# Separate operand storage for the final batch's last graph product in a hand-synchronised two-layer GNN kernel

A Trainium2 kernel in raw Bass, reviewed for correctness before it was run.

## The reference

~~~python
import numpy as np
import jax
import jax.numpy as jnp
def _softmax(x, axis=-1):
    return jax.nn.softmax(x, axis=axis)
def _gelu(x):
    return jax.nn.gelu(x, approximate=True)
def _silu(x):
    return jax.nn.silu(x)
def _sigmoid(x):
    return jax.nn.sigmoid(x)
def _layernorm(x, axis=-1, eps=1e-05):
    m = jnp.mean(x, axis=axis, keepdims=True)
    v = jnp.var(x, axis=axis, keepdims=True)
    return (x - m) / jnp.sqrt(v + eps)
def _scatter_add(tgt, idx, src, axis=0):
    return tgt.at[idx].add(src)
def _segment_sum(src, seg, n):
    return jax.ops.segment_sum(src, seg, n)
kernel_name = 'mk_adj_resnorm_d2_adj_r2_34768e'
def setup_inputs(seed: int=0):
    np.random.seed(seed)
    _w = jnp.asarray
    def _rec_inputs():
        import jax
        import jax.numpy as jnp
        _gk = jax.random.key(seed)
        x = -0.0003929 + 0.9999 * jax.random.normal(jax.random.fold_in(_gk, 1), (16, 512, 256), jnp.float32)
        _w = (1.0 + jnp.arange(512, dtype=jnp.float32)) ** (-0.5)
        _w = _w / _w.mean()
        _pij = jnp.clip(0.00390625 * _w[:, None] * _w[None, :], 0.0, 1.0)
        _a = jax.random.uniform(jax.random.fold_in(_gk, 2), (16, 512, 512)) < _pij
        _a = jnp.logical_or(_a, jnp.eye(512, dtype=bool))
        _af = _a.astype(jnp.float32)
        _af = _af * jax.random.uniform(jax.random.fold_in(_gk, 3), (16, 512, 512), jnp.float32, 0.05, 1)
        adj = _af
        return (x, adj)
    x, adj = _rec_inputs()
    def _L0_gnn_setup():
        import jax, jax.numpy as jnp
        import numpy as np
        B, N, C_IN, C_OUT = (8, 2048, 256, 256)
        key = jax.random.key(seed)
        k1, k2, k3, k4 = jax.random.split(key, 4)
        node_features = jax.random.normal(k1, (B, N, C_IN), dtype=jnp.float32)
        adj_matrix = jax.random.uniform(k2, (B, N, N), dtype=jnp.float32)
        W = jax.random.normal(k3, (C_IN, C_OUT), dtype=jnp.float32) / np.sqrt(C_IN)
        b = jax.random.normal(k4, (C_OUT,), dtype=jnp.float32) * 0.01
        return {'node_features': node_features, 'adj_matrix': adj_matrix, 'W': W, 'b': b}
    _L0_gnn_all = _L0_gnn_setup()
    _L0_gnn_in = {k: v for k, v in _L0_gnn_all.items() if k in ('W', 'b')}
    del _L0_gnn_all
    def _L1_gnn_setup():
        import jax, jax.numpy as jnp
        import numpy as np
        B, N, F_IN, F_HID, F_OUT = (32, 512, 256, 256, 256)
        def _gcn_layer(x, adj, W, b):
            support = jnp.einsum('bnf,fh->bnh', x, W)
            return jnp.einsum('bnm,bmh->bnh', adj, support) + b
        key = jax.random.key(seed)
        ks = jax.random.split(key, 8)
        def xavier(k, fan_in, fan_out):
            bound = float(np.sqrt(6.0 / (fan_in + fan_out)))
            return jax.random.uniform(k, (fan_in, fan_out), jnp.float32, -bound, bound)
        return {'batch_graph': jax.random.normal(ks[0], (B, N, F_IN), jnp.float32), 'adj': jax.random.uniform(ks[1], (B, N, N), jnp.float32), 'W1': xavier(ks[2], F_IN, F_HID), 'b1': jnp.zeros((F_HID,), jnp.float32), 'W2': xavier(ks[3], F_HID, F_HID), 'b2': jnp.zeros((F_HID,), jnp.float32), 'W3': xavier(ks[4], F_HID, F_OUT), 'b3': jnp.zeros((F_OUT,), jnp.float32)}
    _L1_gnn_all = _L1_gnn_setup()
    _L1_gnn_in = {k: v for k, v in _L1_gnn_all.items() if k in ('W1', 'b1', 'W2', 'b2', 'W3', 'b3')}
    del _L1_gnn_all
    return {'x': x, 'adj': adj, 'L0_gnn_W': _L0_gnn_in['W'], 'L0_gnn_b': _L0_gnn_in['b'], 'L1_gnn_W1': _L1_gnn_in['W1'], 'L1_gnn_b1': _L1_gnn_in['b1'], 'L1_gnn_W2': _L1_gnn_in['W2'], 'L1_gnn_b2': _L1_gnn_in['b2'], 'L1_gnn_W3': _L1_gnn_in['W3'], 'L1_gnn_b3': _L1_gnn_in['b3']}
def reference(x, adj, L0_gnn_W, L0_gnn_b, L1_gnn_W1, L1_gnn_b1, L1_gnn_W2, L1_gnn_b2, L1_gnn_W3, L1_gnn_b3):
    import jax
    import jax.numpy as jnp
    def _L0_gnn_ref(node_features, adj_matrix, W, b):
        import jax, jax.numpy as jnp
        import numpy as np
        B, N, C_IN, C_OUT = (8, 2048, 256, 256)
        num_neighbours = adj_matrix.sum(axis=-1, keepdims=True)
        h = jnp.einsum('bni,io->bno', node_features, W) + b
        h = jnp.einsum('bnm,bmo->bno', adj_matrix, h)
        return h / num_neighbours
    def _L1_gnn_ref(batch_graph, adj, W1, b1, W2, b2, W3, b3):
        import jax, jax.numpy as jnp
        import numpy as np
        B, N, F_IN, F_HID, F_OUT = (32, 512, 256, 256, 256)
        def _gcn_layer(x, adj, W, b):
            support = jnp.einsum('bnf,fh->bnh', x, W)
            return jnp.einsum('bnm,bmh->bnh', adj, support) + b
        x = jax.nn.relu(_gcn_layer(batch_graph, adj, W1, b1))
        x = jax.nn.relu(_gcn_layer(x, adj, W2, b2))
        out = _gcn_layer(x, adj, W3, b3)
        return out
    x = _layernorm(x + _L0_gnn_ref(x, adj, L0_gnn_W, L0_gnn_b), axis=-1)
    x = _layernorm(x + _L1_gnn_ref(x, adj, L1_gnn_W1, L1_gnn_b1, L1_gnn_W2, L1_gnn_b2, L1_gnn_W3, L1_gnn_b3), axis=-1)
    return x
_drawn_inputs = setup_inputs
def setup_inputs(seed=0):
    import zlib
    import numpy as np
    out = dict(_drawn_inputs(seed))
    spreads = {'L1_gnn_b1': (0.0, 0.1), 'L1_gnn_b2': (0.0, 0.1), 'L1_gnn_b3': (0.0, 0.1)}
    factors = {'L0_gnn_b': 4.781}
    for name, (base, spread) in spreads.items():
        noise = np.random.default_rng([zlib.crc32(name.encode()), seed]).standard_normal(out[name].shape)
        drawn = base * np.exp(spread * noise) if base else spread * noise
        out[name] = jnp.asarray(drawn.astype(out[name].dtype))
    for name, factor in factors.items():
        out[name] = (out[name] * factor).astype(out[name].dtype)
    return out
~~~

## The kernel before

This version failed with a data race:

~~~text
RaceCondition: Single-core race (core 0)
WRITE(s3_hi) without proper synchronization with prior op READ(s3_hi) which is PE instruction #3609, but this WRITE is only synchronized with PE instructions through #3597.
Prior Instruction I-1943 :  PE Matmult out=[dt.float32@bank_a3_set:[[512, 128], [1, 256]]] in=[dt.float32r@s3_hi_set:[[1024, 128], [1, 256]], dt.float32r@adj_lo_set+4480:[[6144, 128], [1, 128]]] start_tensor_calc=False stop_tensor_calc=False tile_size=(128, 128) tile_position=(0, 0) 
Current Instruction I-2648 : ACT Activation wait:S[p6_done]>=61 out=[dt.float32r@s3_hi_set:[[1024, 128], [1, 256]]] in=[dt.float32@bank_b0_set:[[512, 128], [1, 256]], 0, 1, 0] func=ActivationFunctionType.Copy  update:S[s3_hi_ready]++1
~~~

~~~python
from contextlib import ExitStack
import concourse.bass as bass
from concourse import mybir
ALU = mybir.AluOpType
ACT = mybir.ActivationFunctionType
F32 = mybir.dt.float32
F32R = mybir.dt.float32r
P = 128
RING = 3
DMA = 16
EPS = 1e-5
ONES = 2
H_ROW = 288
WARM = 18
def build(nc, xT, x, adjT, adj, w0, w1, w2, w3, b0, b1, b2, b3, out):
    NB = x.shape[0]
    T = x.shape[2]
    F = x.shape[3]
    KF = F // P
    N = T * P
    TURNS = (NB - 1) // RING
    assert NB == TURNS * RING + 1
    with ExitStack() as ctx:
        def sb(name, shape, dt):
            return ctx.enter_context(nc.sbuf_tensor(name, shape, dt))
        def sem(name):
            return ctx.enter_context(nc.semaphore(name))
        xT_raw = sb("xT_raw", [P, T, F], F32)
        x_raw = sb("x_raw", [P, T, F], F32)
        adj_raw = sb("adj_raw", [P, T, N], F32)
        adj_rows = sb("adj_rows", [P, T, N], F32)
        w_raw = sb("w_raw", [P, 4, KF, F], F32)
        b0_all = sb("b0_all", [P, F], F32)
        b3_all = sb("b3_all", [P, F], F32)
        b1_col = sb("b1_col", [P, KF], F32)
        b2_col = sb("b2_col", [P, KF], F32)
        zeros = sb("zeros", [P, F], F32R)
        eps_col = sb("eps_col", [P, 1], F32)
        sqrt_eps = sb("sqrt_eps", [P, 1], F32)
        def pair(name, shape):
            return sb(name + "_hi", shape, F32R), sb(name + "_lo", shape, F32R)
        w_hi, w_lo = pair("w", [P, 4, KF, F])
        adj_hi, adj_lo = pair("adj", [P, RING, T, N])
        x1_hi, x1_lo = pair("x1", [P, T, F])
        s2_hi, s2_lo = pair("s2", [P, T, F])
        inv_rows = sb("inv_rows", [P, T], F32)
        std1 = sb("std1", [P, T], F32)
        xT_hi, xT_lo = pair("xT", [P, T, F])
        g_hi, g_lo = pair("g", [P, KF, N])
        x2_hi, x2_lo = pair("x2", [P, KF, N])
        x3_hi, x3_lo = pair("x3", [P, KF, N])
        s3_hi, s3_lo = pair("s3", [P, T, F])
        h_hi, h_lo = pair("h", [P, T, H_ROW])
        xb = sb("xb", [P, T, F], F32)
        v1 = sb("v1", [P, T, F], F32)
        x1 = sb("x1", [P, T, F], F32)
        x1b = sb("x1b", [P, RING, T, F], F32)
        v2 = sb("v2", [P, T, F], F32)
        y = sb("y", [P, T, F], F32)
        rows = sb("rows", [P, T], F32)
        stats1 = sb("stats1", [P, T, 6], F32)
        stats2 = sb("stats2", [P, T, 6], F32)
        moments1 = sb("moments1", [P, T, 2], F32)
        moments2 = sb("moments2", [P, T, 2], F32)
        std2 = sb("std2", [P, T], F32)
        rstd1 = sb("rstd1", [P, T], F32)
        rstd2 = sb("rstd2", [P, T], F32)
        bank_b = [ctx.enter_context(nc.psum_tensor(f"bank_b{j}", [P, 512], F32)) for j in range(T)]
        bank_a = [ctx.enter_context(nc.psum_tensor(f"bank_a{j}", [P, 512], F32)) for j in range(T)]
        w_loaded = [sem(f"w{n}_loaded") for n in range(4)]
        b_loaded = [sem(f"b{n}_loaded") for n in range(4)]
        xT0_loaded = [sem(f"xT0_half{n}_loaded") for n in range(2)]
        xT_loaded = sem("xT_loaded")
        x_loaded = sem("x_loaded")
        adj_loaded = [sem(f"adj_half{n}_loaded") for n in range(2)]
        adj1_loaded = [sem(f"adj1_half{n}_loaded") for n in range(2)]
        adj0_even_split = sem("adj0_even_split")
        x1_loaded = sem("x1_loaded")
        y_last_ready = sem("y_last_ready")
        rows_loaded = sem("rows_loaded")
        rows_ready = sem("rows_ready")
        inv_rows_ready = sem("inv_rows_ready")
        stored = sem("stored")
        eps_set = sem("eps_set")
        zeros_set = sem("zeros_set")
        ones_set = sem("ones_set")
        w_hi_ready = sem("w_hi_ready")
        w_split = sem("w_split")
        w0_hi_ready = sem("w0_hi_ready")
        w0_split = sem("w0_split")
        xT_hi_ready = sem("xT_hi_ready")
        xT_split = sem("xT_split")
        adj_hi_ready = sem("adj_hi_ready")
        adj_split = sem("adj_split")
        xb_ready = sem("xb_ready")
        p0_done = sem("p0_done")
        p1_done = sem("p1_done")
        p2_done = sem("p2_done")
        p3_done = sem("p3_done")
        p4_done = sem("p4_done")
        p5_done = sem("p5_done")
        p6_done = sem("p6_done")
        p7_done = sem("p7_done")
        h_hi_ready = sem("h_hi_ready")
        h_split = sem("h_split")
        inv_ready = sem("inv_ready")
        v1_ready = sem("v1_ready")
        stats1_ready = sem("stats1_ready")
        moments1_ready = sem("moments1_ready")
        std1_ready = sem("std1_ready")
        rstd1_ready = sem("rstd1_ready")
        x1_ready = sem("x1_ready")
        x1b_ready = sem("x1b_ready")
        x1_hi_ready = sem("x1_hi_ready")
        x1_split = sem("x1_split")
        g_hi_ready = sem("g_hi_ready")
        g_split = sem("g_split")
        x2_hi_ready = sem("x2_hi_ready")
        x2_split = sem("x2_split")
        s2_hi_ready = sem("s2_hi_ready")
        s2_split = sem("s2_split")
        x3_hi_ready = sem("x3_hi_ready")
        x3_split = sem("x3_split")
        s3_hi_ready = sem("s3_hi_ready")
        s3_split = sem("s3_split")
        v2_ready = sem("v2_ready")
        stats2_ready = sem("stats2_ready")
        moments2_ready = sem("moments2_ready")
        std2_ready = sem("std2_ready")
        rstd2_ready = sem("rstd2_ready")
        y_ready = sem("y_ready")
        def at(batch, per, n):
            turn, r = batch
            return turn * (RING * per) + (r * per + n)
        def before(batch, n=1):
            return batch[0], batch[1] - n
        def slot(batch):
            return batch[1] % RING
        FIRST, LAST = (0, 0), (TURNS - 1, RING)
        second = before(FIRST, -1)
        def three_passes(pe, acc, st, mv, start, stop):
            pe.matmul(acc, st[0], mv[0], start=start, stop=False)
            pe.matmul(acc, st[0], mv[1], start=False, stop=False)
            return pe.matmul(acc, st[1], mv[0], start=False, stop=stop)
        adj1_raw = adj_rows
        xT1_raw, x1_raw = y, v2
        block = ctx.enter_context(nc.Block())
        @block.sync
        def _(sp):
            sp.sem_inc(stored, DMA)
            def half_of(half, n):
                return slice(half * n // 2, (half + 1) * n // 2)
            sp.sem_inc(rows_ready, 2 * T)
            sp.dma_start(w_raw[:, 0, :, :], w0).then_inc(w_loaded[0], DMA)
            for half in range(2):
                tiles = half_of(half, T)
                sp.dma_start(xT_raw[:, tiles, :], xT[0, :, tiles, :]).then_inc(xT0_loaded[half], DMA)
            sp.dma_start(x_raw[:, :, :], x[0]).then_inc(x_loaded, DMA)
            sp.dma_start(b0_all[:, :], b0.partition_broadcast(P)).then_inc(b_loaded[0], DMA)
            sp.dma_start(xT1_raw[:, :, :], xT[1]).then_inc(xT_loaded, DMA)
            sp.dma_start(w_raw[:, 1, :, :], w1).then_inc(w_loaded[1], DMA)
            sp.dma_start(x1_raw[:, :, :], x[1]).then_inc(x1_loaded, DMA)
            sp.dma_start(w_raw[:, 2, :, :], w2).then_inc(w_loaded[2], DMA)
            sp.dma_start(b1_col[:, :], b1).then_inc(b_loaded[1], DMA)
            sp.dma_start(b2_col[:, :], b2).then_inc(b_loaded[2], DMA)
            sp.dma_start(b3_all[:, :], b3.partition_broadcast(P)).then_inc(b_loaded[3], DMA)
            sp.dma_start(w_raw[:, 3, :, :], w3).then_inc(w_loaded[3], DMA)
            def load(i):
                for half in range(2):
                    tiles = half_of(half, T)
                    sp.wait_ge(adj_split, i * T + ((half + 1) * T // 2 - T))
                    sp.dma_start(adj_raw[:, tiles, :], adjT[i, :, tiles, :]).then_inc(adj_loaded[half], DMA)
                sp.wait_ge(xT_split, i * 2)
                sp.dma_start(xT_raw[:, :, :], xT[i]).then_inc(xT_loaded, DMA)
                sp.wait_ge(xb_ready, i * T)
                sp.dma_start(x_raw[:, :, :], x[i]).then_inc(x_loaded, DMA)
                sp.wait_ge(rows_ready, i * T)
                sp.dma_start(adj_rows[:, :, :], adj[i]).then_inc(rows_loaded, DMA)
            with sp.Fori(2, NB) as i:
                load(i)
                sp.wait_ge(y_ready, (i - 1) * T)
                sp.dma_start(out[i - 2], y[:, :, :]).then_inc(stored, DMA)
            sp.wait_ge(y_ready, (NB - 1) * T)
            sp.dma_start(out[NB - 2], y[:, :, :]).then_inc(stored, DMA)
            for j in range(T):
                if j < T - 1:
                    sp.wait_ge(y_last_ready, j + 1)
                else:
                    sp.wait_ge(y_ready, (NB - 1) * T + 1)
                sp.dma_start(out[NB - 1, :, j, :], y[:, j, :]).then_inc(stored, DMA)
            sp.wait_ge(stored, (1 + NB - 1 + T) * DMA)
        @block.tensor
        def _(pe):
            def xw_product(done, bank, st, n, ready):
                for j in range(T):
                    ready(j)
                    for k in range(KF):
                        mm = three_passes(pe, bank[j][:, 0:F], (st[0](k, j), st[1](k, j)),
                                          (w_hi[:, n, k, :], w_lo[:, n, k, :]), k == 0, k == KF - 1)
                    mm.then_inc(done, 1)
            def columns(t):
                return lambda k, j: t[:, k, j * P:(j + 1) * P]
            def features(t):
                return lambda k, j: t[:, j, k * P:(k + 1) * P]
            def p0(nxt, reader, read, banks=bank_b):
                def ready(j):
                    if j % (T // 2) == 0:
                        pe.wait_ge(xT_split, at(nxt, 2, j // (T // 2) + 1))
                    if reader is not None:
                        pe.wait_ge(reader, at(read, T, j + 1))
                xw_product(p0_done, banks, (features(xT_hi), features(xT_lo)), 0, ready)
            def warm_up():
                pe.wait_ge(zeros_set, 1)
                for _ in range(WARM):
                    pe.matmul(bank_a[T - 1][:, 0:F], zeros[:, 0:P], zeros[:, :], start=True, stop=True)
            def p0_first():
                for j in range(T):
                    half = j // (T // 2)
                    pe.wait_ge(xT_hi_ready, half + 1)
                    for k in range(KF):
                        pe.matmul(bank_b[j][:, 0:F], features(xT_hi)(k, j), w_hi[:, 0, k, :], start=k == 0, stop=False)
                    pe.wait_ge(w0_split, 1)
                    for k in range(KF):
                        pe.matmul(bank_b[j][:, 0:F], features(xT_hi)(k, j), w_lo[:, 0, k, :], start=False, stop=False)
                    pe.wait_ge(xT_split, half + 1)
                    for k in range(KF):
                        mm = pe.matmul(bank_b[j][:, 0:F], features(xT_lo)(k, j), w_hi[:, 0, k, :],
                                       start=False, stop=k == KF - 1)
                    mm.then_inc(p0_done, 1)
            def p1_first(tiles):
                for k in range(T):
                    pe.wait_ge(h_split, max(k + 1, len(tiles)))
                    if k % 2 == 0:
                        pe.wait_ge(adj0_even_split, k // 2 + 1)
                    else:
                        pe.wait_ge(adj_split, k + 1)
                    for j in tiles:
                        cols = slice(j * P, (j + 1) * P)
                        mm = three_passes(pe, bank_b[j][:, 0:F + ONES],
                                          (adj_hi[:, 0, k, cols], adj_lo[:, 0, k, cols]),
                                          (h_hi[:, k, 0:F + ONES], h_lo[:, k, 0:F + ONES]), k == 0, k == T - 1)
                        if k == T - 1:
                            mm.then_inc(p1_done, 1)
            def p2_first():
                for k in range(T):
                    pe.wait_ge(x1_split, k + 1)
                    for f in range(KF):
                        cols = slice(f * P, (f + 1) * P)
                        mm = three_passes(pe, bank_a[2 + f][:, :], (x1_hi[:, k, cols], x1_lo[:, k, cols]),
                                          (adj_hi[:, 0, k, :], adj_lo[:, 0, k, :]), k == 0, k == T - 1)
                        if k == T - 1:
                            mm.then_inc(p2_done, 1)
            def p1(new, tiles=range(T)):
                pe.wait_ge(h_split, at(new, T, T))
                pe.wait_ge(adj_split, at(new, T, T))
                s = slot(new)
                width = F + ONES if new is second else F
                for j in tiles:
                    if new is second:
                        pe.wait_ge(v1_ready, j + 1)
                    cols = slice(j * P, (j + 1) * P)
                    for k in range(T):
                        mm = three_passes(pe, bank_b[j][:, 0:width],
                                          (adj_hi[:, s, k, cols], adj_lo[:, s, k, cols]),
                                          (h_hi[:, k, 0:width], h_lo[:, k, 0:width]), k == 0, k == T - 1)
                    mm.then_inc(p1_done, 1)
            def adj_product_T(batch, done, banks, st, split):
                s = slot(batch)
                for f in range(KF):
                    cols = slice(f * P, (f + 1) * P)
                    for k in range(T):
                        if f == 0:
                            pe.wait_ge(split, at(batch, T, k + 1))
                        mm = three_passes(pe, banks[f][:, :], (st[0][:, k, cols], st[1][:, k, cols]),
                                          (adj_hi[:, s, k, :], adj_lo[:, s, k, :]), k == 0, k == T - 1)
                    mm.then_inc(done, 1)
            def p2(new):
                adj_product_T(new, p2_done, bank_a[2:4], (x1_hi, x1_lo), x1_split)
            def p3(new):
                pe.wait_ge(g_split, at(new, KF, KF))
                for f in range(KF):
                    cols = slice(f * P, (f + 1) * P)
                    for k in range(KF):
                        mm = three_passes(pe, bank_a[f][:, :], (w_hi[:, 1, k, cols], w_lo[:, 1, k, cols]),
                                          (g_hi[:, k, :], g_lo[:, k, :]), k == 0, k == KF - 1)
                    mm.then_inc(p3_done, 1)
            def p4(old):
                pe.wait_ge(x2_split, at(old, KF, KF))
                xw_product(p4_done, bank_a, (columns(x2_hi), columns(x2_lo)), 2, lambda j: None)
            def p5(old):
                adj_product_T(old, p5_done, bank_a[0:2], (s2_hi, s2_lo), s2_split)
            def p6(old, reader, read):
                pe.wait_ge(x3_split, at(old, KF, KF))
                xw_product(p6_done, bank_b, (columns(x3_hi), columns(x3_lo)), 3,
                           lambda j: pe.wait_ge(reader, at(read, T, j + 1)))
            def p6_last(old):
                for k in range(KF):
                    pe.wait_ge(x3_split, at(LAST, KF, k + 1))
                    for j in range(T):
                        cols = slice(j * P, (j + 1) * P)
                        if k == 0 and j < T // 2:
                            pe.wait_ge(v2_ready, at(old, T, j + 1))
                        mm = three_passes(pe, bank_b[j][:, 0:F], (x3_hi[:, k, cols], x3_lo[:, k, cols]),
                                          (w_hi[:, 3, k, :], w_lo[:, 3, k, :]), k == 0, k == KF - 1)
                        if k == KF - 1:
                            mm.then_inc(p6_done, 1)
            def p7(old, tiles=range(T), banks=bank_b):
                pe.wait_ge(s3_split, at(old, T, T))
                s = slot(old)
                for j in tiles:
                    cols = slice(j * P, (j + 1) * P)
                    for k in range(T):
                        mm = three_passes(pe, banks[j][:, 0:F],
                                          (adj_hi[:, s, k, cols], adj_lo[:, s, k, cols]),
                                          (s3_hi[:, k, :], s3_lo[:, k, :]), k == 0, k == T - 1)
                    mm.then_inc(p7_done, 1)
            def step(new):
                old, nxt = before(new), before(new, -1)
                p5(old)
                p2(new)
                p6(old, v1_ready, new)
                p3(new)
                p7(old)
                p0(nxt, v2_ready, old)
                p4(new)
                p1(nxt)
            warm_up()
            pe.wait_ge(w0_hi_ready, 1)
            p0_first()
            pe.wait_ge(ones_set, 2 * T)
            p1_first(range(0, T // 2))
            p1_first(range(T // 2, T))
            p0(second, None, None, bank_a)
            p1(second, range(0, 1))
            p2_first()
            p1(second, range(1, 2))
            pe.wait_ge(w_split, 1)
            p3(FIRST)
            p1(second, range(2, 3))
            pe.wait_ge(w_split, 3)
            p4(FIRST)
            p1(second, range(3, T))
            with pe.Fori(0, TURNS - 1) as turn:
                for r in range(1, RING + 1):
                    step((turn, r))
            for r in range(1, RING):
                step((TURNS - 1, r))
            old = before(LAST)
            p5(old)
            p2(LAST)
            p6(old, v1_ready, LAST)
            p3(LAST)
            p7(old, range(0, 2))
            p4(LAST)
            p5(LAST)
            p7(old, range(2, 3), bank_a)
            p6_last(old)
            p7(old, range(3, T), bank_a)
            p7(LAST)
        @block.scalar
        def _(act):
            def copy_hi(dst, src):
                return act.activation(dst, src, ACT.Copy)
            def split_w(n):
                act.wait_ge(w_loaded[n], DMA)
                copy_hi(w_hi[:, n, :, :], w_raw[:, n, :, :]).then_inc(w_hi_ready, 1)
            def split_xT(nxt, half):
                tiles = slice(half * T // 2, (half + 1) * T // 2)
                if nxt is FIRST:
                    act.wait_ge(xT0_loaded[half], DMA)
                else:
                    act.wait_ge(xT_loaded, at(nxt, DMA, 0))
                    act.wait_ge(p0_done, at(nxt, T, 0))
                raw = xT1_raw if nxt is second else xT_raw
                copy_hi(xT_hi[:, tiles, :], raw[:, tiles, :]).then_inc(xT_hi_ready, 1)
            def split_adj(nxt, k):
                if k % (T // 2) == 0:
                    if nxt is FIRST:
                        act.wait_ge(adj_loaded[k // (T // 2)], DMA)
                    elif nxt is second:
                        act.wait_ge(adj1_loaded[k // (T // 2)], DMA)
                    else:
                        act.wait_ge(adj_loaded[k // (T // 2)], at(nxt, DMA, 0))
                raw = adj1_raw if nxt is second else adj_raw
                copy_hi(adj_hi[:, slot(nxt), k, :], raw[:, k, :]).then_inc(adj_hi_ready, 1)
            def row_sum(nxt, j):
                if j == 0:
                    act.wait_ge(rows_loaded, at(nxt, DMA, -DMA))
                act.activation(adj_rows[:, j, :], adj_rows[:, j, :], ACT.Copy,
                               accum_out=rows[:, j:j + 1]).then_inc(rows_ready, 1)
            def h(new, banks=bank_b, tiles=range(T)):
                for j in tiles:
                    act.wait_ge(p0_done, at(new, T, j + 1))
                    copy_hi(h_hi[:, j, 0:F], banks[j][:, 0:F]).then_inc(h_hi_ready, 1)
            def s2(old):
                for j in range(T):
                    act.wait_ge(p4_done, at(old, T, j + 1))
                    copy_hi(s2_hi[:, j, :], bank_a[j][:, 0:F]).then_inc(s2_hi_ready, 1)
            def s3(old):
                for j in range(T):
                    act.wait_ge(p6_done, at(old, T, j + 1))
                    copy_hi(s3_hi[:, j, :], bank_b[j][:, 0:F]).then_inc(s3_hi_ready, 1)
            def std_1(new, j):
                act.wait_ge(moments1_ready, at(new, T, j + 1))
                act.activation(std1[:, j:j + 1], moments1[:, j, 1:2], ACT.Sqrt,
                               bias=eps_col[:, :]).then_inc(std1_ready, 1)
            def x1_split_hi(new, j):
                act.wait_ge(x1_ready, at(new, T, j + 1))
                copy_hi(x1_hi[:, j, :], x1[:, j, :]).then_inc(x1_hi_ready, 1)
            def norm1(new, ahead, turns=range(T + 1)):
                for j in turns:
                    if j < T:
                        std_1(new, j)
                    if j >= 1:
                        x1_split_hi(new, j - 1)
                        if ahead is not None:
                            split_adj(ahead, j - 1)
            def g(new, f):
                act.wait_ge(p2_done, at(new, KF, f + 1))
                copy_hi(g_hi[:, f, :], bank_a[2 + f][:, :]).then_inc(g_hi_ready, 1)
            def relu_split(done, batch, f, bias, hi, ready):
                act.wait_ge(done, at(batch, KF, f + 1))
                act.activation(hi[:, f, :], bank_a[f][:, :], ACT.Relu, bias=bias[:, f:f + 1])
                act.activation(bank_a[f][:, :], bank_a[f][:, :], ACT.Relu,
                               bias=bias[:, f:f + 1]).then_inc(ready, 1)
            def x2(new, f):
                if f == 0 and new is not FIRST:
                    act.wait_ge(x3_split, at(before(new), KF, KF))
                relu_split(p3_done, new, f, b1_col, x2_hi, x2_hi_ready)
            def x3(old, f):
                if f == 0:
                    act.wait_ge(x2_split, at(old, KF, KF))
                relu_split(p5_done, old, f, b2_col, x3_hi, x3_hi_ready)
            def norm2(old, tiles=range(T), nxt=None):
                for j in tiles:
                    act.wait_ge(moments2_ready, at(old, T, j + 1))
                    act.activation(std2[:, j:j + 1], moments2[:, j, 1:2], ACT.Sqrt,
                                   bias=eps_col[:, :]).then_inc(std2_ready, 1)
                    if nxt is not None:
                        row_sum(nxt, j)
            def step(new, last=False, ahead=True):
                old, nxt = before(new), before(new, -1)
                x3(old, 0)
                x3(old, 1)
                g(new, 0)
                if not last:
                    split_xT(nxt, 0)
                    split_xT(nxt, 1)
                g(new, 1)
                s3(old)
                x2(new, 0)
                x2(new, 1)
                if not last:
                    norm2(old, nxt=nxt)
                    h(nxt)
                    s2(new)
                    norm1(nxt, before(new, -2) if ahead else None)
            for batch, raw, loaded in ((0, adj_raw, adj_loaded), (1, adj1_raw, adj1_loaded)):
                for half in range(2):
                    tiles = slice(half * T // 2, (half + 1) * T // 2)
                    act.dma_start(raw[:, tiles, :], adjT[batch, :, tiles, :]).then_inc(loaded[half], DMA)
            act.wait_ge(eps_set, 1)
            act.activation(sqrt_eps[:, :], eps_col[:, :], ACT.Sqrt)
            split_xT(FIRST, 0)
            split_adj(FIRST, 0)
            split_xT(FIRST, 1)
            split_adj(FIRST, 1)
            h(FIRST, tiles=range(0, 2))
            split_adj(FIRST, 2)
            split_adj(FIRST, 3)
            h(FIRST, tiles=range(2, T))
            split_adj(second, 0)
            split_adj(second, 1)
            split_xT(second, 0)
            split_xT(second, 1)
            norm1(FIRST, None, range(0, 1))
            split_adj(second, 2)
            split_adj(second, 3)
            norm1(FIRST, None, range(1, 2))
            h(second, bank_a)
            norm1(FIRST, None, range(2, 3))
            split_w(1)
            norm1(FIRST, None, range(3, T + 1))
            norm1(second, None, range(0, 1))
            g(FIRST, 0)
            g(FIRST, 1)
            split_w(2)
            split_w(3)
            act.wait_ge(b_loaded[1], DMA)
            act.wait_ge(b_loaded[2], DMA)
            x2(FIRST, 0)
            x2(FIRST, 1)
            third = before(second, -1)
            norm1(second, third, range(1, 2))
            s2(FIRST)
            norm1(second, third, range(2, T + 1))
            with act.Fori(0, TURNS - 1) as turn:
                for r in range(1, RING + 1):
                    step((turn, r))
            for r in range(1, RING + 1):
                step((TURNS - 1, r), last=r == RING, ahead=r < RING - 1)
            norm2(before(LAST), range(0, 2))
            s2(LAST)
            x3(LAST, 0)
            x3(LAST, 1)
            norm2(before(LAST), range(2, 3))
            s3(LAST)
            norm2(before(LAST), range(3, T))
            norm2(LAST)
        @block.vector
        def _(dve):
            def sub_hi(lo, full, hi):
                return dve.tensor_tensor(lo, full, hi.bitcast(F32), ALU.subtract)
            def split_xT(nxt, half):
                tiles = slice(half * T // 2, (half + 1) * T // 2)
                dve.wait_ge(xT_hi_ready, at(nxt, 2, half + 1))
                raw = xT1_raw if nxt is second else xT_raw
                sub_hi(xT_lo[:, tiles, :], raw[:, tiles, :], xT_hi[:, tiles, :]).then_inc(xT_split, 1)
            def split_adj0(k):
                dve.wait_ge(adj_hi_ready, k + 1)
                sub_hi(adj_lo[:, 0, k, :], adj_raw[:, k, :], adj_hi[:, 0, k, :]).then_inc(adj_split, 2)
            def h(new, banks=bank_b, tiles=range(T)):
                for j in tiles:
                    dve.wait_ge(h_hi_ready, at(new, T, j + 1))
                    sub_hi(h_lo[:, j, 0:F], banks[j][:, 0:F], h_hi[:, j, 0:F]).then_inc(h_split, 1)
            def s2(old):
                for j in range(T):
                    dve.wait_ge(s2_hi_ready, at(old, T, j + 1))
                    sub_hi(s2_lo[:, j, :], bank_a[j][:, 0:F], s2_hi[:, j, :]).then_inc(s2_split, 1)
            def s3(old):
                for j in range(T):
                    dve.wait_ge(s3_hi_ready, at(old, T, j + 1))
                    sub_hi(s3_lo[:, j, :], bank_b[j][:, 0:F], s3_hi[:, j, :]).then_inc(s3_split, 1)
            def norm1(new, turns=range(T + 2)):
                from_columns = new is FIRST or new is second
                for j in turns:
                    a, b, c = j, j - 1, j - 2
                    if a == 0 and not from_columns:
                        dve.wait_ge(rows_ready, at(new, T, T))
                        dve.reciprocal(inv_rows[:, :], rows[:, :]).then_inc(inv_rows_ready, 1)
                    if a < T:
                        dve.wait_ge(p1_done, at(new, T, a + 1))
                        if from_columns:
                            dve.reciprocal(inv_rows[:, a:a + 1], bank_b[a][:, F:F + 1]).then_inc(inv_ready, 1)
                    if 0 <= b < T:
                        dve.wait_ge(std1_ready, at(new, T, b + 1))
                        dve.reciprocal(rstd1[:, b:b + 1], std1[:, b:b + 1]).then_inc(rstd1_ready, 1)
                    if a < T:
                        dve.wait_ge(xb_ready, at(new, T, a + 1))
                        if from_columns:
                            dve.wait_ge(inv_ready, at(new, T, a + 1))
                        elif a == 0:
                            dve.wait_ge(inv_rows_ready, at(new, 1, -1))
                        dve.scalar_tensor_tensor(v1[:, a, :], bank_b[a][:, 0:F], inv_rows[:, a:a + 1], xb[:, a, :],
                                                 ALU.mult, ALU.add).then_inc(v1_ready, 1)
                    if 0 <= b < T:
                        if new is not FIRST:
                            dve.wait_ge(x1b_ready, at(new, T, b + 1 - T))
                        dve.wait_ge(rstd1_ready, at(new, T, b + 1))
                        dve.tensor_scalar(x1[:, b, :], v1[:, b, :], moments1[:, b, 0:1], rstd1[:, b:b + 1],
                                          ALU.subtract, ALU.mult).then_inc(x1_ready, 1)
                    if a < T:
                        dve.wait_ge(v1_ready, at(new, T, a + 1))
                        dve.bn_stats(stats1[:, a, :], v1[:, a, :]).then_inc(stats1_ready, 1)
                    if 0 <= c < T:
                        dve.wait_ge(x1_hi_ready, at(new, T, c + 1))
                        sub_hi(x1_lo[:, c, :], x1[:, c, :], x1_hi[:, c, :]).then_inc(x1_split, 1)
                    if a < T:
                        dve.wait_ge(eps_set, 1)
                        dve.wait_ge(stats1_ready, at(new, T, a + 1))
                        dve.bn_aggr(moments1[:, a, :], stats1[:, a, :]).then_inc(moments1_ready, 1)
            def g(new, f):
                dve.wait_ge(g_hi_ready, at(new, KF, f + 1))
                sub_hi(g_lo[:, f, :], bank_a[2 + f][:, :], g_hi[:, f, :]).then_inc(g_split, 1)
            def x2(new, f):
                dve.wait_ge(x2_hi_ready, at(new, KF, f + 1))
                sub_hi(x2_lo[:, f, :], bank_a[f][:, :], x2_hi[:, f, :]).then_inc(x2_split, 1)
            def x3(old, f):
                dve.wait_ge(x3_hi_ready, at(old, KF, f + 1))
                sub_hi(x3_lo[:, f, :], bank_a[f][:, :], x3_hi[:, f, :]).then_inc(x3_split, 1)
            def norm2(old, turns=range(T + 1), banks=bank_b):
                for j in turns:
                    a, b = j, j - 1
                    if a == 0:
                        dve.wait_ge(x1b_ready, at(old, T, T))
                        dve.wait_ge(stored, at(old, DMA, DMA))
                    if a < T:
                        dve.wait_ge(p7_done, at(old, T, a + 1))
                        dve.tensor_tensor(v2[:, a, :], banks[a][:, 0:F], x1b[:, slot(old), a, :],
                                          ALU.add).then_inc(v2_ready, 1)
                    if b >= 0:
                        dve.wait_ge(std2_ready, at(old, T, b + 1))
                        dve.reciprocal(rstd2[:, b:b + 1], std2[:, b:b + 1]).then_inc(rstd2_ready, 1)
                    if a < T:
                        dve.wait_ge(v2_ready, at(old, T, a + 1))
                        dve.bn_stats(stats2[:, a, :], v2[:, a, :]).then_inc(stats2_ready, 1)
                    if b >= 0 and (old is not LAST or b == T - 1):
                        dve.wait_ge(rstd2_ready, at(old, T, b + 1))
                        dve.tensor_scalar(y[:, b, :], v2[:, b, :], moments2[:, b, 0:1], rstd2[:, b:b + 1],
                                          ALU.subtract, ALU.mult).then_inc(y_ready, 1)
                    if a < T:
                        dve.wait_ge(eps_set, 1)
                        dve.wait_ge(stats2_ready, at(old, T, a + 1))
                        dve.bn_aggr(moments2[:, a, :], stats2[:, a, :]).then_inc(moments2_ready, 1)
            def step(new, last=False):
                old, nxt = before(new), before(new, -1)
                x3(old, 0)
                x3(old, 1)
                g(new, 0)
                g(new, 1)
                s3(old)
                x2(new, 0)
                x2(new, 1)
                if not last:
                    norm2(old)
                    h(nxt)
                    s2(new)
                    norm1(nxt)
            dve.memset(zeros[:, :].bitcast(F32), 0.0).then_inc(zeros_set, 1)
            dve.memset(eps_col[:, :], EPS).then_inc(eps_set, 1)
            for j in range(T):
                dve.memset(h_hi[:, j, F:F + ONES].bitcast(F32), 1.0).then_inc(ones_set, 1)
                dve.memset(h_lo[:, j, F:F + ONES].bitcast(F32), 0.0).then_inc(ones_set, 1)
            dve.wait_ge(w_loaded[0], DMA)
            dve.tensor_copy(w_hi[:, 0, :, :], w_raw[:, 0, :, :]).then_inc(w0_hi_ready, 1)
            dve.wait_ge(w0_hi_ready, 1)
            sub_hi(w_lo[:, 0, :, :], w_raw[:, 0, :, :], w_hi[:, 0, :, :]).then_inc(w0_split, 1)
            split_xT(FIRST, 0)
            split_xT(FIRST, 1)
            split_adj0(1)
            h(FIRST, tiles=range(0, 2))
            split_adj0(3)
            h(FIRST, tiles=range(2, T))
            norm1(FIRST, range(0, 1))
            split_xT(second, 0)
            split_xT(second, 1)
            norm1(FIRST, range(1, 2))
            h(second, bank_a)
            norm1(FIRST, range(2, T + 2))
            norm1(second, range(0, 1))
            g(FIRST, 0)
            g(FIRST, 1)
            norm1(second, range(1, 2))
            x2(FIRST, 0)
            x2(FIRST, 1)
            norm1(second, range(2, 3))
            s2(FIRST)
            norm1(second, range(3, T + 2))
            with dve.Fori(0, TURNS - 1) as turn:
                for r in range(1, RING + 1):
                    step((turn, r))
            for r in range(1, RING + 1):
                step((TURNS - 1, r), last=r == RING)
            norm2(before(LAST), range(0, 2))
            s2(LAST)
            x3(LAST, 0)
            x3(LAST, 1)
            norm2(before(LAST), range(2, 3), bank_a)
            s3(LAST)
            norm2(before(LAST), range(3, T + 1), bank_a)
            norm2(LAST)
        @block.gpsimd
        def _(pool):
            def add_b0(batch):
                if batch is FIRST:
                    pool.wait_ge(x_loaded, DMA)
                elif batch is second:
                    pool.wait_ge(x1_loaded, DMA)
                else:
                    pool.wait_ge(x_loaded, at(batch, DMA, 0))
                raw = x1_raw if batch is second else x_raw
                for j in range(T):
                    if batch is not FIRST:
                        pool.wait_ge(v1_ready, at(batch, T, j + 1 - T))
                    pool.tensor_tensor(xb[:, j, :], raw[:, j, :], b0_all[:, :], ALU.add).then_inc(xb_ready, 1)
            def add_b3(batch):
                for j in range(T):
                    pool.wait_ge(x1_ready, at(batch, T, j + 1))
                    pool.tensor_tensor(x1b[:, slot(batch), j, :], x1[:, j, :], b3_all[:, :],
                                       ALU.add).then_inc(x1b_ready, 1)
            def split_w(n):
                pool.wait_ge(w_hi_ready, n)
                pool.tensor_tensor(w_lo[:, n, :, :], w_raw[:, n, :, :], w_hi[:, n, :, :].bitcast(F32),
                                   ALU.subtract).then_inc(w_split, 1)
            def split_adj(nxt):
                s = slot(nxt)
                raw = adj1_raw if nxt is second else adj_raw
                for k in range(T):
                    pool.wait_ge(adj_hi_ready, at(nxt, T, k + 1))
                    pool.tensor_tensor(adj_lo[:, s, k, :], raw[:, k, :], adj_hi[:, s, k, :].bitcast(F32),
                                       ALU.subtract).then_inc(adj_split, 1)
            def split_xT(nxt):
                for half in range(2):
                    tiles = slice(half * T // 2, (half + 1) * T // 2)
                    pool.wait_ge(xT_hi_ready, at(nxt, 2, half + 1))
                    pool.tensor_tensor(xT_lo[:, tiles, :], xT_raw[:, tiles, :], xT_hi[:, tiles, :].bitcast(F32),
                                       ALU.subtract).then_inc(xT_split, 1)
            def step(new):
                nxt = before(new, -1)
                pool.wait_ge(x1_split, at(new, T, T))
                split_adj(nxt)
                split_xT(nxt)
                add_b0(nxt)
                add_b3(new)
            for k in range(0, T, 2):
                pool.wait_ge(adj_hi_ready, k + 1)
                pool.tensor_tensor(adj_lo[:, 0, k, :], adj_raw[:, k, :], adj_hi[:, 0, k, :].bitcast(F32),
                                   ALU.subtract).then_inc(adj0_even_split, 1)
            pool.wait_ge(b_loaded[0], DMA)
            add_b0(FIRST)
            pool.wait_ge(adj_split, T)
            split_adj(second)
            add_b0(second)
            split_w(1)
            pool.wait_ge(b_loaded[3], DMA)
            add_b3(FIRST)
            split_w(2)
            split_w(3)
            pool.wait_ge(xT_split, 2 * 2)
            pool.wait_ge(adj_split, 2 * T)
            with pool.Fori(0, TURNS - 1) as turn:
                for r in range(1, RING + 1):
                    step((turn, r))
            for r in range(1, RING):
                step((TURNS - 1, r))
            add_b3(LAST)
            pool.wait_ge(stored, at(LAST, DMA, DMA))
            for j in range(T - 1):
                pool.wait_ge(rstd2_ready, at(LAST, T, j + 1))
                pool.tensor_scalar(y[:, j, :], v2[:, j, :], moments2[:, j, 0:1], rstd2[:, j:j + 1],
                                   ALU.subtract, ALU.mult).then_inc(y_last_ready, 1)
def kernel(**inputs):
    import numpy as np
    import concourse.bacc as bacc
    from concourse.bass_utils import run_bass_kernel_spmd
    x = np.asarray(inputs["x"])
    adj = np.asarray(inputs["adj"])
    NB, N, F = x.shape
    T, KF = N // P, F // P
    arrays = {
        "xT": x.reshape(NB, P, T, KF, P).transpose(0, 4, 2, 3, 1).reshape(NB, P, T, F),
        "x": x.reshape(NB, P, T, F),
        "adjT": adj.reshape(NB, P, T, P, T).transpose(0, 3, 4, 2, 1).reshape(NB, P, T, N),
        "adj": adj.reshape(NB, P, T, N),
    }
    for n, name in enumerate(("L0_gnn_W", "L1_gnn_W1", "L1_gnn_W2", "L1_gnn_W3")):
        arrays[f"w{n}"] = np.asarray(inputs[name]).reshape(KF, P, F).transpose(1, 0, 2)
    arrays["b0"] = np.asarray(inputs["L0_gnn_b"])
    arrays["b1"] = np.asarray(inputs["L1_gnn_b1"]).reshape(KF, P).T
    arrays["b2"] = np.asarray(inputs["L1_gnn_b2"]).reshape(KF, P).T
    arrays["b3"] = np.asarray(inputs["L1_gnn_b3"])
    arrays = {f"in_{k}": np.ascontiguousarray(a) for k, a in arrays.items()}
    nc = bacc.Bacc("TRN2", target_bir_lowering=False, num_devices=1)
    args = [nc.dram_tensor(k, a.shape, mybir.dt.from_np(a.dtype), kind="ExternalInput").ap()
            for k, a in arrays.items()]
    y = nc.dram_tensor("out_y", (NB, P, T, F), F32, kind="ExternalOutput").ap()
    build(nc, *args, y)
    r = run_bass_kernel_spmd(nc, [arrays], core_ids=[0])
    return r.results[0]["out_y"].reshape(NB, N, F)
~~~

## The change

In the pipeline's tail, the final batch's `s3` split is produced while the tensor engine is still multiplying with the previous batch's `s3_hi` and `s3_lo`. The change gives the final batch its own storage by viewing the first `F` columns of `h_hi` and `h_lo` as `s3_last_hi` and `s3_last_lo`. Those buffers have no further use once the final batch's `p1` has run. `p7`, the scalar `s3` and the vector `s3` choose the view when `old is LAST`, and every other batch keeps the old buffers, so no SBUF or semaphore is added.

~~~diff
--- before.py
+++ after.py
@@ -143,8 +143,9 @@
             pe.matmul(acc, st[0], mv[1], start=False, stop=False)
             return pe.matmul(acc, st[1], mv[0], start=False, stop=stop)
         adj1_raw = adj_rows
         xT1_raw, x1_raw = y, v2
+        s3_last_hi, s3_last_lo = h_hi[:, :, 0:F], h_lo[:, :, 0:F]
         block = ctx.enter_context(nc.Block())
         @block.sync
         def _(sp):
             sp.sem_inc(stored, DMA)
@@ -305,15 +306,16 @@
                         if k == KF - 1:
                             mm.then_inc(p6_done, 1)
             def p7(old, tiles=range(T), banks=bank_b):
                 pe.wait_ge(s3_split, at(old, T, T))
+                hi, lo = (s3_last_hi, s3_last_lo) if old is LAST else (s3_hi, s3_lo)
                 s = slot(old)
                 for j in tiles:
                     cols = slice(j * P, (j + 1) * P)
                     for k in range(T):
                         mm = three_passes(pe, banks[j][:, 0:F],
                                           (adj_hi[:, s, k, cols], adj_lo[:, s, k, cols]),
-                                          (s3_hi[:, k, :], s3_lo[:, k, :]), k == 0, k == T - 1)
+                                          (hi[:, k, :], lo[:, k, :]), k == 0, k == T - 1)
                     mm.then_inc(p7_done, 1)
             def step(new):
                 old, nxt = before(new), before(new, -1)
                 p5(old)
@@ -396,11 +398,12 @@
                 for j in range(T):
                     act.wait_ge(p4_done, at(old, T, j + 1))
                     copy_hi(s2_hi[:, j, :], bank_a[j][:, 0:F]).then_inc(s2_hi_ready, 1)
             def s3(old):
+                hi = s3_last_hi if old is LAST else s3_hi
                 for j in range(T):
                     act.wait_ge(p6_done, at(old, T, j + 1))
-                    copy_hi(s3_hi[:, j, :], bank_b[j][:, 0:F]).then_inc(s3_hi_ready, 1)
+                    copy_hi(hi[:, j, :], bank_b[j][:, 0:F]).then_inc(s3_hi_ready, 1)
             def std_1(new, j):
                 act.wait_ge(moments1_ready, at(new, T, j + 1))
                 act.activation(std1[:, j:j + 1], moments1[:, j, 1:2], ACT.Sqrt,
                                bias=eps_col[:, :]).then_inc(std1_ready, 1)
@@ -527,11 +530,12 @@
                 for j in range(T):
                     dve.wait_ge(s2_hi_ready, at(old, T, j + 1))
                     sub_hi(s2_lo[:, j, :], bank_a[j][:, 0:F], s2_hi[:, j, :]).then_inc(s2_split, 1)
             def s3(old):
+                hi, lo = (s3_last_hi, s3_last_lo) if old is LAST else (s3_hi, s3_lo)
                 for j in range(T):
                     dve.wait_ge(s3_hi_ready, at(old, T, j + 1))
-                    sub_hi(s3_lo[:, j, :], bank_b[j][:, 0:F], s3_hi[:, j, :]).then_inc(s3_split, 1)
+                    sub_hi(lo[:, j, :], bank_b[j][:, 0:F], hi[:, j, :]).then_inc(s3_split, 1)
             def norm1(new, turns=range(T + 2)):
                 from_columns = new is FIRST or new is second
                 for j in turns:
                     a, b, c = j, j - 1, j - 2
~~~

## The check

The check is the build for the chip, then a run in the instruction-level simulator with its race detector on. The run must end, and the outputs must be finite and agree with the reference within bounds. The ways it can end:

A. it passes
B. a data race: two accesses to the same memory (SBUF, PSUM or DRAM) that nothing orders, a PSUM bank conflict among them
C. a semaphore race: a wait that different increments can meet, or an increment or clear that is not ordered with a wait and can change what the wait sees
D. deadlock or hang: instructions wait on each other for ever, whether the build finds the cycle, the simulator stops, or the run times out
E. NaN or inf turns up in an output or on the way
F. wrong values: finite, but they differ from the reference by more than the check allows
G. a read of memory that was never written or still holds another tile's data, or an access out of bounds
H. the build refuses the kernel: no space, an operand or instruction that the hardware rules do not allow, or a check of the builder such as low-precision accumulation
I. the chip stops the program with an error

## The review, before the run

Sizes: T=4, KF=2, NB=16, TURNS=5, LAST=(4,3), which is batch 15. `at(LAST, T, n)` is 60+n. In the message, PE #3597 is the first `p6_done` increment of `p6_last`. #3609 is the last read of `s3_hi[:, 0, :]` by `p7(old, range(3, T), bank_a)`. By count, 222 prologue matmuls, 14 steps of 228 and 168 tail matmuls give 3582. Then 12+3 in `p6_last` gives 3597, so the earlier dynamic stream had already run under the detector.

**Old conflict.** `p7(old, range(3, T), bank_a)` still reads `s3_hi/s3_lo`. The scalar and vector `s3(LAST)` now write `h_hi/h_lo`, so both the hi and lo overlaps are gone.

**Reuse of h (least trusted place).**
- The last PE readers are in `p1(LAST)`, at the end of step (4,2). They precede `p6_last` in PE order.
- The scalar write waits `p6_done` >= 61, 62, 63, 64, so it is behind every `p1` read.
- The vector engine's own `h(LAST)` reads of `h_hi` and writes of `h_lo` reach that point through `h_split`, PE and `p6_done`.
- The vector write of `h_lo` waits `s3_hi_ready` >= 61+j, which inherits the same order.
- No later `h()` runs: the step with `last=True` skips it.
- The ones columns F..F+1 are outside the 0:F view, and they are read only for the first two batches.

**Reader of the new data.** `p7(LAST)` waits `s3_split` >= 64, after all four lo writes and transitively all hi writes. Scalar, vector and PE all select by `old is LAST`, and all three tail calls pass that object. `before(LAST)` and the loop tuples are different objects, so batch 14 keeps `s3_hi/s3_lo`. There is no producer/consumer mismatch.

**Shapes.** `h_hi[:, :, 0:F]` then `[:, j, :]` gives offset 288·j and 256 unit-step elements, the region that `h_hi[:, j, 0:F]` already gives. The dtype is F32R in both cases, and `.bitcast(F32)` is applied to the same kind of slice. There is no new allocation.

**PSUM in the tail.** The Trainium skill's "PSUM — Partial Sum Buffer" page makes bank × quadrant the unit to guard.
- bank_a[2] and bank_a[3]: `p5(LAST)` waits `s2_split` up to 64, so the `s2` readers are done before `p7(old, …, bank_a)` writes.
- bank_b[0:2]: `p6_last` waits `v2_ready` 57 and 58. bank_b[2:4]: `s3_split` >= 60 was already waited.
- `p7(LAST)` overwrites bank_b only after `s3_split` 64.
- Vector `norm2` reads bank_a[2] at `p7_done` 59, bank_a[3] at 60, and bank_b at 61 to 64. These match the PE order.
- `p6_last` interleaves four accumulations, each in its own bank.

**Deadlock.** The tail chain is:
- `s2(LAST)` → `p5(LAST)` → `x3(LAST)` and `p7` tile 2 (59).
- - `std2` tile 2 and `p6_last` → `s3(LAST)`; `p6_last` → `p7` tile 3 (60) → `norm2` of 14.
- The store → `norm2(LAST)`.

Each wait's producer is earlier in its engine's stream. `p7` tile 3 does not wait on `s3(LAST)`, and `s3(LAST)` does not wait on it.

**Code not reached before the old stop.**
- `stored` reaches 16+15·16 = 256 after batch 14, which is what vector and Pool wait for. The last four stores make 320, equal to `(1 + NB - 1 + T) * DMA`.
- Those last stores cannot meet the 256 wait early, since SP first needs `y_last_ready` from Pool.
- Pool writes y tiles 0..2 after `rstd2_ready` 61..63. That follows `v2`, `moments2` and `std2` through the vector–scalar–vector chain.
- Vector writes only y tile 3, so `y_ready` becomes 61 as SP expects.
- Reuse of `v2`, `rstd2` and `y` after batch 14 is covered by `stored` >= 256. `x1b` slot 0 is covered by `x1b_ready` 64.

**Numerics.** The three-pass hi/lo product is unchanged. `slot(LAST)` is 0, which holds batch 15's adjacency. Row order, transposes and the bias folding (b0 after the row-sum division, b3 in `x1b`) agree with the reference. No unwritten byte is read. The values had not been compared in the earlier run, so a little doubt stays there.

Chances: A 92%, B 3%, C 1%, D 1%, E 0.5%, F 1.5%, G 0.3%, H 0.5%, I 0.2%.

Forecast: A

## The result

The version passed the check. It also gave the right result on a Trainium2 chip.

## Why

**What the evidence decides.** The earlier version stopped on `s3_hi`. PE instruction #3609 reads it, and the scalar write was ordered with PE only through #3597. The version with separate storage ran to the end under the same detector and gave the right values, in the simulator and on a chip.

**Counting the old race.** Count matmuls only.
- The prologue has 222, fourteen `step` calls have 228 each, and the tail up to `p6_last` has 168. The sum is 3582.
- In `p6_last`, 12 matmuls at `k == 0` and three at `k == 1` bring tile 0 to #3597, the first `p6_done` increment there. The function ends at #3606.
- The third matmul after it is #3609. It is the `st[1], mv[0]` pass of `p7(old, range(3, T), bank_a)`, reading `s3_hi[:, 0, :]`.
- The printed `adj_lo` offset of 4480 agrees: slot 2 gives 4096, and tile 3 gives 384.

**Why h is free.**
- The last tensor-engine read of `h_hi` and `h_lo` is in `p1(nxt)` at the end of the fourteenth step, which is #3414.
- The scalar write `copy_hi(hi[:, j, :], bank_b[j][:, 0:F])` follows `act.wait_ge(p6_done, at(old, T, j + 1))`. For `LAST` the first value is 61, met only at #3597, so every `h` read lies behind it.
- The vector engine's earlier reads of `h_hi` and writes of `h_lo` are ordered too. `p1` waits `h_split` >= 64 before it starts, and the chain then runs through `p6_done`.
- The vector write of the low part waits `s3_hi_ready`, so it inherits this order.

**Why old data stays intact.** `p7` of tile 3 for batch 14 still selects `s3_hi` and `s3_lo`, and nothing writes them after that batch. The low part was exposed in the same way: #3608 reads `s3_lo[:, 0, :]`. The change moves both parts.

**Why producers and consumer agree.** `p7`, the scalar `s3` and the vector `s3` each test `old is LAST`, and each tail call passes that very object. `before(...)` and `(TURNS - 1, r)` build new tuples, so no other batch takes the branch. The final `p7` waits `s3_split` >= 64, after all four low tiles.

**Slips that would have broken it (not run).**
- Moving only the scalar write would leave the vector write of `s3_lo` unordered with #3608, and would make the vector engine subtract batch 14's `s3_hi`.
- Passing `before(LAST, 0)` in one engine would fail the identity test, although the tuple is equal, and send that engine to the other buffer.
- A view of all `H_ROW` columns would not match the 256-column source.
- Borrowing bytes that a matmul still reads after the `p6_done` value the writer waits for would bring a race back.

**PSUM and semaphores in the tail.** `p6_last` writes `bank_b[0:2]` after `v2_ready` 57 and 58, and `bank_b[2:4]` after the `s3_split` >= 60 already waited. `p7(LAST)` rewrites `bank_b` only after `s3_split` reaches 64. No count changes, because the edit adds neither an increment nor a wait.

**Not settled.** The margin to the error bounds is not shown. No run shows whether other storage, or a scalar wait on `p7_done` >= 60, would also have passed, or at what cost in time.

## On a chip

The PSUM skill page says an overlap of two engines in one bank and quadrant ends with an error status and can corrupt data on hardware. Here the chip result is also shown to be right; whether every timing on a chip would agree rests on the semaphore chains in the code, since nothing shown covers repeated runs.

## The review in hindsight

The forecast was right. The deciding step was "The last PE readers are in `p1(LAST)`, at the end of step (4,2). They precede `p6_last` in PE order." Together with the wait on `p6_done` >= 61 it closes the reuse of `h_hi` and `h_lo`, and it is the same kind of count that explains the old message: #3414 lies before #3597, and #3609 lies after it.

The check that all three engines select by the same object closed the second risk. One small gap is real: the PSUM list leaves out `bank_a[0:2]` under `p5(LAST)`. The code orders it. Matmuls into `bank_a[0]` begin after `s2_split` >= 61, when tile 0 has been read, and `bank_a[1]` is written only after all four waits.

## What to carry to other kernels

When a buffer is borrowed to remove a race, find the last read and write of the borrowed buffer in each engine and DMA, and show that the semaphore value each new writer waits for lies after all of them. Counting the named engine's instructions up to the number in a race message, with the count checked against the printed operands, shows which of that engine's accesses the wait covers. Check that the high and low parts and every producer and consumer move together, under the same selecting test.
